# A change to a kernel

A Trainium2 kernel in raw Bass. Each change is traced through the code before it is run; then its result is given, and at the end why.

## The inputs

From the reference program:

~~~python
kernel_name = 'mk_flamingo_gated_d2_seqx_r8_1b9f37'
~~~

The reference program's inputs, by name, type and shape:

~~~text
x: float32 [16, 128, 256]
ctx_1024: float32 [16, 128, 128]
mask_BxS2_bf1: bool [16, 128]
g_xattn: float32 [2]
g_ffn: float32 [2]
L0_xattn_Wq: float32 [256, 2048]
L0_xattn_Wk: float32 [128, 2048]
L0_xattn_Wv: float32 [128, 2048]
L0_xattn_Wo: float32 [2048, 256]
L0_xattn_gq: float32 [128]
L0_xattn_gk: float32 [128]
L0_ffn_gate_W_packed: int32 [2048, 128]
L0_ffn_gate_scales: float32 [2048, 8]
L0_ffn_up_W_packed: int32 [2048, 128]
L0_ffn_up_scales: float32 [2048, 8]
L0_ffn_down_W_packed: int32 [256, 1024]
L0_ffn_down_scales: float32 [256, 64]
L1_xattn_Wq: float32 [256, 2048]
L1_xattn_Wk: float32 [128, 1024]
L1_xattn_Wv: float32 [128, 1024]
L1_xattn_Wo: float32 [2048, 256]
L1_ffn_W_router: float32 [8, 256]
L1_ffn_W_sgate: float32 [1, 256]
L1_ffn_Ws_gate_up: float32 [256, 1408]
L1_ffn_Ws_down: float32 [704, 256]
L1_ffn_We_gate_up: float32 [8, 256, 352]
L1_ffn_We_down: float32 [8, 176, 256]
~~~

## The kernel

This version passes the check below. Parts that the changes do not touch are left out, as marked.

~~~python
from contextlib import ExitStack
import concourse.bass as bass
from concourse import mybir
F32 = mybir.dt.float32
F32R = mybir.dt.float32r
I32 = mybir.dt.int32
U8 = mybir.dt.uint8
F8 = mybir.dt.float8e3
ALU = mybir.AluOpType
ACT = mybir.ActivationFunctionType
AX = mybir.AxisListType
P = 128
B = 16
D = 256
KD = D // P
H = 16
GB = 4
G = B // GB
N = GB * P
QH = 4
NQ = H // QH
EPS = 1e-5
MASKED = -float(2 ** 100)
SKV = 8
# ... lines 25 to 27 left out
NF0 = 2048
def f32(ap):
    return ap.bitcast(F32)
class Core:
    def __init__(self, nc, ctx):
        self.nc, self.ctx = nc, ctx
        self.x = self.sb("x_sb", [P, B, D])
        self.ident = self.sb("ident", [P, P])
        self.gates = self.sb("gates", [P, 4])
        self.half = self.sb("half", [P, 16])
        self.bn, self.mv, self.rstd = self.sb("bn", [P, GB, 6]), self.sb("mv", [P, 7, GB]), self.sb("rstd", [P, GB])
        self.bank = [ctx.enter_context(nc.psum_tensor(f"bank{i}", [P, N], F32)) for i in range(8)]
        self.sems = []
        self.x_loaded = self.sem("x_loaded_first"), self.sem("x_loaded_rest")
    def sem(self, name):
        self.sems.append(self.nc.alloc_semaphore(name))
        return self.sems[-1]
    def recycle_semaphores(self, kept):
        self.nc.clear_and_free_semaphores([s for s in self.sems if s not in kept])
        self.sems = list(kept)
        self.nc.all_engine_barrier()
    def sb(self, name, shape, dt=F32):
        return self.ctx.enter_context(self.nc.sbuf_tensor(name, shape, dt))
    def two_views(self, name, shape, ctx):
        offset = (self.nc.sbuf_base + 31) // 32 * 32
        rounded = ctx.enter_context(self.nc.sbuf_tensor(f"{name}_lo", shape, F32R))
        return self.nc.alloc_sbuf_tensor_at(f"{name}_raw", shape, F32, offset=offset), rounded
def three_pass(nc, out, w, x, start, stop):
    nc.tensor.matmul(out, w[0], x[0], start=start, stop=False)
    nc.tensor.matmul(out, w[0], x[1], start=False, stop=False)
    return nc.tensor.matmul(out, w[1], x[0], start=False, stop=stop)
class TokenNorm:
    def __init__(self, nc, core, name, tiles=None):
        self.nc, self.core = nc, core
        self.bn, self.mv, self.rstd = tiles or (core.bn, core.mv, core.rstd)
        self.stats_ready, self.halves_ready, self.moments_ready, self.rstd_ready = self.sems = [
            core.sem(f"{n}_{name}") for n in ("stats_ready", "halves_ready", "moments_ready", "rstd_ready")]
    def statistics(self, dve, m):
        for b in range(GB):
            self.batch_statistics(m, b)
        self.moments(dve, m)
    def batch_statistics(self, m, b):
        self.nc.vector.bn_stats(self.bn[:, b, :], flat(self.core.x[:, bass.ds(m * GB + b, 1), :])).then_inc(self.stats_ready, 1)
    def moments(self, dve, m):
        nc, bn, mv = self.nc, self.bn, self.mv
        mean_e, dev_e, mean_o, dev_o = (bn[:, :, k] for k in (1, 2, 4, 5))
        dve.wait_ge(self.stats_ready, m * GB + GB)
        nc.vector.tensor_tensor(mv[:, 2, :], mean_e, mean_o, ALU.add)
        nc.vector.tensor_tensor(mv[:, 3, :], mean_e, mean_o, ALU.subtract)
        nc.vector.tensor_tensor(mv[:, 4, :], dev_e, dev_o, ALU.add).then_inc(self.halves_ready, 1)
        dve.wait_ge(self.halves_ready, m * 2 + 1)
        nc.vector.tensor_scalar(mv[:, 0, :], mv[:, 2, :], 0.5, None, ALU.mult)
        nc.vector.scalar_tensor_tensor(out=mv[:, 5, :], in0=mv[:, 3, :], scalar=0.25, in1=mv[:, 3, :], op0=ALU.mult, op1=ALU.mult)
        nc.vector.tensor_scalar(mv[:, 6, :], mv[:, 4, :], 1.0 / D, EPS, ALU.mult, ALU.add).then_inc(self.halves_ready, 1)
        dve.wait_ge(self.halves_ready, m * 2 + 2)
        nc.vector.tensor_tensor(mv[:, 1, :], mv[:, 6, :], mv[:, 5, :], ALU.add).then_inc(self.moments_ready, 1)
    def root(self, pool, m):
        pool.wait_ge(self.moments_ready, m + 1)
        self.nc.gpsimd.tensor_tensor(self.rstd[:, :], self.mv[:, 1, :], self.core.half[:, 0:GB], ALU.pow).then_inc(self.rstd_ready, 1)
    def normalise(self, dve, m, xn, ready):
        for b in range(GB):
            self.normalise_batch(dve, m, b, xn, ready)
    def normalise_batch(self, dve, m, b, xn, ready):
        if b == 0:
            dve.wait_ge(self.rstd_ready, m + 1)
        last = self.nc.vector.tensor_scalar(xn[:, b, :], flat(self.core.x[:, bass.ds(m * GB + b, 1), :]), self.mv[:, 0, b:b + 1],
                                            self.rstd[:, b:b + 1], ALU.subtract, ALU.mult)
        if b == GB - 1:
            last.then_inc(ready, 1)
def credit(name):
    return {"k_summed": 2, "pc_ready": 1, "out_read": 1}.get(name, 0)
def flat(ap):
    return ap.rearrange("p a b -> p (a b)")
class EarlyWeights:
    def __init__(self, nc, core, offset, a):
# ... lines 103 to 111 stand in the diff
        sp.dma_start(self.v[:, :], a["L1_xattn_Wv"]).then_inc(self.loaded["v"], 16)
# ... lines 113 to 118 stand in the diff
            region = self.rows_in[e * REGION:(e + 1) * REGION].rearrange("(n p) w -> p n w", p=P)
            sp.dma_start(region, blank[:, :].unsqueeze(1).to_broadcast([P, REGION // P, PAY])).then_inc(sent, 16)
        sp.wait_ge(sent, 16 * E)
class SecondWeights:
    PER = {"UV": SKV // 4, "UK": SKV // 4, "UC": G, "UQ": H // 2, "UO": H // 2, "UM": H // 2}
    RELEASED = {"UO": "products_split", "UM": "products_split"}
    def __init__(self, nc, core, a, w, early, ctx):
        def sb(name, shape, dt=F32):
            return ctx.enter_context(nc.sbuf_tensor(f"{name}_p1", shape, dt))
# ... lines 128 to 139 stand in the diff
        scores = [name for _, name, *_ in order].index("S")
        early = [(name, i) for _, name, i, _ in order[:scores] if name in self.PER]
        self.banks = {unit: (0, 1, 4, 5, 6, 7)[n % 6] if unit in early else n % 2 for n, unit in enumerate(self.units)}
        self.count = {}
        for unit in self.units:
            kind = unit[0] in self.RELEASED
            self.count[unit] = 1 + sum((u[0] in self.RELEASED) == kind for u in self.count)
        self.early_products = sum(u[0] in self.RELEASED for u in early)
        self.products = sum(u[0] in self.RELEASED for u in self.units)
    def bank(self, name, i):
# ... lines 150 to 156 stand in the diff
    def made(self, engine, unit):
        engine.wait_ge(self.products_split if unit[0] in self.RELEASED else self.copied, self.count[unit])
    def tensor_step(self, pe, name, i):
        nc, core, out = self.nc, self.core, self.bank(name, i)
        for unit in reversed(self.units[:self.units.index((name, i))]):
            if self.banks[unit] == self.banks[(name, i)]:
                self.made(pe, unit)
                break
        if name == "UO":
            if i == 0:
                pe.wait_ge(self.early.loaded["o"], 16)
            if i % 4 == 0:
                self.made(pe, ("UV", i // 4))
            for h in (2 * i, 2 * i + 1):
                last = nc.tensor.matmul(out[:, h % 2 * D:(h % 2 + 1) * D], self.v_t[:, h * SKV // H, :], self.early.o[:, h, :], start=True, stop=True)
        elif name == "UM":
            if i % 4 == 0:
                self.made(pe, ("UK", i // 4))
            self.made(pe, ("UQ", i))
            for a in range(4):
                h, k = divmod(4 * i + a, KD)
# ... lines 178 to 188 stand in the diff
                    source = (self.early.v if name == "UV" else self.early.k)[:, n * P:(n + 1) * P]
                last = nc.tensor.transpose(out[:, a * P:(a + 1) * P], source, core.ident[:, :])
        last.then_inc(self.filled, 1)
    def product(self, name, i, part, bank):
        if name == "UO":
            return flat(self.w["vo"][part][:, 2 * i:2 * i + 2, :]), bank[:, :]
        return (self.w["q"][part].rearrange("p k (h c) -> p h k c", c=P)[:, 2 * i:2 * i + 2, :, :],
                bank[:, :].rearrange("p (h k c) -> p h k c", h=2, k=KD))
    def scalar_step(self, act, name, i):
        nc, bank = self.nc, self.bank(name, i)
        act.wait_ge(self.filled, self.units.index((name, i)) + 1)
        if name in self.RELEASED:
            target, source = self.product(name, i, 0, bank)
            nc.scalar.activation(target, source, ACT.Copy).then_inc(self.products_hi, 1)
            return
        if name == "UQ":
            target = self.q_t[:, 2 * i:2 * i + 2, :, :].rearrange("p h k c -> p (h k c)")
        elif name == "UC":
            target = self.w["ctx_t"][:, i * N:(i + 1) * N]
        else:
            target = flat((self.v_t if name == "UV" else self.k_t)[:, 4 * i:4 * i + 4, :])
        nc.scalar.activation(target, bank[:, :], ACT.Copy).then_inc(self.copied, 1)
    def vector_step(self, dve, name, i):
        nc, w = self.nc, self.w
        if name == "MB":
            dve.wait_ge(self.loaded_m, 32)
            nc.vector.tensor_scalar(w["bias"][:, :], self.maskrow[:, :], 1.0, -MASKED, ALU.subtract, ALU.mult)
            nc.vector.tensor_copy(w["mask_col"][:, :], self.maskcol8[:, :])
        elif name in self.RELEASED:
            dve.wait_ge(self.products_hi, self.count[(name, i)])
            bank = self.bank(name, i)
            (hi, _), (lo, source) = (self.product(name, i, part, bank) for part in range(2))
            nc.vector.tensor_tensor(lo, source, f32(hi), ALU.subtract).then_inc(self.products_split, 1)
def quad_order(j):
    text = """
        K0 S1 Kc0 X0 EX0 Sm1 W0 R0 Kq0 K1 K2 W1 Rp0 K3 EX1 Kc1 Kq1 Kc2 Kr0 Kc3 X1 T0 R1 Th0 Kq2 S2 Kr1 Tl0 Kq3
        Q0 C0 Rp1 T1 Q1 Kr2 S3 Qv0 Kr3 Sm2 Ch0 KN0 QT0 Cl0 Th1 Qv1 KH0 Qq0 W2 EX2 Sm3 QTc0 Tl1 Q2 R2 Qr0 EX3 C1
        Rp2 Qq1 QT1 Qv2 Q3 Ch1 R3 Qr1 T2 QTc1 Cl1 Qv3 Qq2 Qr2 KT0 Th2 KH1 Tl2 CT0 KTc0 W3 KH2 KT1 Rp3 QT2 C2 Qq3
        KH3 LNA0 KTc1 E0 QTc2 Ch2 E1 T3 KT2 Th3 KTc2 KT3 KTc3 Qp0 Qp1 Qp2 Cl2 QT3 Tl3 QTc3 LNB0 C3 Qr3 Ch3
        CT1 Cl3 Qp3 CN0 S4 Sm4"""
    only = {"LNA": 2, "LNB": 2, "X": 3, "CT": 2, "CN": NQ - 1, "E": NQ}
    order = []
    for word in text.split():
        name, i = word.rstrip("01234"), int(word[-1])
        if only.get(name, j) == j:
            order.append((name, i % GB, j + i // GB))
    return order
def second_order():
    early = {(0, 0): "LA0", (0, 1): "LA1", (0, 2): "PL0", (0, 3): "E0 E1", (1, 0): "NA0", (1, 1): "NA1", (1, 2): "LB0", (1, 3): "LB1", (2, 0): "LB2",
             (2, 1): "LB3", (2, 2): "X0 X1", (3, 1): "CM0"}
    late = {(0, 0): "RQ1", (0, 1): "RK0 LA2 LA3", (0, 2): "PL1", (0, 3): "SC0", (1, 0): "LM0 SC1", (1, 1): "NA2 NA3 SC2", (1, 2): "NM0 SC3",
            (1, 3): "NB0 NB1", (2, 0): "NB2 NB3", (2, 1): "NX0 NX1", (2, 3): "RT0 RL0", (3, 1): "RS0", (3, 2): "RQ0", (3, 3): "CN0"}
    early_last = {(0, 2): "PL0", (0, 3): "E0 E1", (1, 0): "NA0", (1, 1): "NA3"}
    late_last = {(0, 0): "RQ1", (0, 1): "RK0", (0, 2): "PL1", (0, 3): "SC0", (1, 0): "NA1 NA2 SC1", (1, 1): "NM0 SC2", (1, 2): "NB0 NB1 SC3",
                 (1, 3): "NB2 NB3", (2, 0): "NX0 NX1", (2, 1): "RT0 RL0", (2, 2): "RS0", (2, 3): "RQ0"}
    final = """
        T0 Th0 Tl0 W0 EX1 S2 R1 Rp1 Sm2 C0 Ch0 Cl0 EA2 RQ1
        T1 Th1 Tl1 W1 EX2 S3 R2 Rp2 Sm3 SH0 C1 Ch1 Cl1 EA3 RK0
# ... lines 247 to 253 stand in the diff
        group, j = divmod(k + i // GB - 1, NQ)
        if k + i // GB < G * NQ:
            order.extend((group, name, i % GB, j + 1) for name in names.split())
    def project(i, k):
        group, j = divmod(k - 1, NQ)
        if k < G * NQ:
            order.extend((group, name, i, j) for name in ("Q", "Qc"))
    def beside(words, g, routed):
        for word in words.split():
            name, i = word[:-1], int(word[-1])
            if name in ROUTE:
                if routed >= 0:
                    order.append((routed + 1, name, i, NQ - 1))
            elif name in NEXT:
                if g + 1 < G:
                    order.append((g, name, i, NQ - 1))
            elif g:
                order.append((g - 1, name, i, NQ))
    for word in start.split():
        if word[:-1] in PREPARE:
            order.append((0, word[:-1], int(word[-1]), 0))
        elif word[0] == "Q":
            project(int(word[-1]), 0)
        else:
            beside(word, -1, -1)
    heads("S Sm EA EX", 0, 0)
    heads("S Sm EA", 1, 0)
    beside("CM0 CN0", -1, -1)
    heads("R Rp", 0, 0)
    project(0, 1)
    project(1, 1)
    order.extend((0, "UM", i, 0) for i in (6, 7))
    for k in range(G * NQ - 1):
        g, q = divmod(k, NQ)
        routed = g - 1 if q else g - 2
        for i in range(GB):
            ahead, behind = ((early_last, late_last) if g == G - 1 else (early, late))
            heads("T Th Tl", i, k)
            beside(ahead.get((q, i), ""), g, routed)
            if k:
                heads("W", i, k)
            heads("EX", i + 1, k)
            heads("S", i + 2, k)
            heads("R Rp", i + 1, k)
            heads("Sm", i + 2, k)
            heads("C Ch Cl", i, k)
            beside(" ".join(w for w in behind.get((q, i), "").split() if w[:-1] != "SC"), g, routed)
            beside(" ".join(w for w in behind.get((q, i), "").split() if w[:-1] == "SC"), g, g - 2)
            heads("EA", i + 2, k)
            project(*((i + 2, k + 1) if i < 2 else (i - 2, k + 2)))
            if (k, i) == (1, 0):
                order.append((0, "SR", 0, NQ - 1))
    for word in final.split():
        name, i = word.rstrip("0123456789"), int(word[-1])
        if name in ROUTE:
            order.append((G - 1, name, i, NQ - 1))
        elif name in ("SH", "XF", "WB", "E"):
            order.append((G - 1, name, i, NQ))
        else:
            heads(name, i, G * NQ - 1)
    return order
ROUTE = ("SR", "NA", "NM", "NB", "NX", "RT", "RL", "RS", "RQ", "RK", "PL", "SC")
NEXT = ("LNA", "LNB", "LA", "LM", "LB", "X", "CT", "CM", "CN")
PROJ = ("K", "Kc", "Kq", "Kr", "KN", "KH", "KT", "KTc", "Q", "Qc", "Qv", "Qq", "Qr", "Qp", "QT", "QTc")
WEIGHTS = ("WK", "WQ", "VT", "VTc", "VO", "VOc")
PREPARE = ("UV", "UK", "UC", "UO", "UQ", "UM", "MB")
RING = ("X", "CT", "K", "Q", "KT", "QT", "SR", "NX", "RT", "RK", "XF", "VT", "VO")
DRAINED = {"Kc": "K", "Qc": "Q", "Qv": "Q", "KTc": "KT", "QTc": "QT", "RL": "RT", "PL": "RK", "VTc": "VT", "VOc": "VO"}
def orders_of():
    def each(j, *names):
        return [(name, i, j) for i in range(4) for name in names]
    pre = NQ - 1
    def listed(text):
        return [(word.rstrip("0123"), int(word[-1]), pre) for word in text.split()]
    start = listed("""
        WK0 CT0 CT1 LNA0 K0 Kc0 K1 Kc1 Kq0 LNB0 Kr0 K2 Kc2 Kq1 Kr1 K3 Kc3 Kq2 Kr2 WQ0 X0 X1 Kq3 Kr3 KN0 KH0 KH1 KH2 KH3 WK1 WQ1 VT0 VTc0 VT1 VTc1
# ... lines 330 to 347 left out
def attention(nc, core, block, layer, w, a, gate_up, norm, norm_after, packed, router, prep):
    L = layer
    ctx_dram = a["ctx_1024"]
    with ExitStack() as ctx:
        def sb(name, shape, dt=F32):
            return ctx.enter_context(nc.sbuf_tensor(f"{name}_a{L}", shape, dt))
# ... lines 354 to 356 left out
        def sem(name):
            if name not in sems:
                sems[name] = core.sem(f"{name}_a{L}")
            return sems[name]
        q = sb("q", [P, 2, QH, N])
# ... lines 362 to 364 left out
        xt = w["xt"] if L == 1 else pair("xt", [P, KD, N])
# ... lines 366 to 412 left out
        if L == 0:
# ... lines 414 to 416 left out
            for part, order in orders.items():
                ring = [s for s in order if s[0] in RING]
                shift = len(ring) % 2 if part == "start" else 0
                rings[part] = ring, {s: (n + shift) % 2 for n, s in enumerate(ring)}
# ... lines 421 to 427 left out
        def walk(emit):
            if L == 0:
# ... lines 430 to 433 left out
                with emit.engine.Fori(1, G - 1) as g:
                    for s in orders["body"]:
                        emit("body", g, *s)
                for s in orders["last"]:
                    emit("last", G - 1, *s)
# ... lines 439 to 447 left out
        def _(sp):
# ... lines 449 to 454 left out
            if L == 0:
# ... lines 456 to 462 left out
                def queries_of(t):
                    sp.dma_start(w["q_raw"][:, :, columns(t)], a["L0_xattn_Wq"].rearrange("(k p) n -> p k n", p=P)[:, :, columns(t)]).then_inc(sem(f"wq_loaded{t}"), 16)
# ... lines 465 to 476 left out
                for m in range(1, G):
# ... lines 478 to 483 left out
            with sp.Fori(1, G) as g:
                sp.wait_ge(sem("cn_ready"), g)
                load(g)
            sp.wait_ge(filled["Q"], 4 * G * NQ)
# ... lines 488 to 492 left out
        def _(pe):
# ... lines 494 to 513 left out
            def step(part, g, name, i, j):
# ... lines 515 to 537 left out
                elif name == "VO":
# ... lines 539 to 541 left out
                    for h in (2 * i, 2 * i + 1):
                        last = nc.tensor.matmul(bank[:, h % 2 * D:(h % 2 + 1) * D], w["v_t"][:, h, :], w["o_raw"][:, h, :], start=True, stop=True)
# ... lines 544 to 611 left out
                elif name == "W":
# ... lines 613 to 621 left out
                    for b in range(GB):
                        last = three_pass(nc, out_of(b), [a[:, (j - 1) % 2, b, i, :] for a in pc], [a[:, hh, :] for a in w["vo"]],
                                          hh == 0 and b % 2 == 0, hh == H - 1 and b % 2 == 1)
                    last.then_inc(sem("w_done"), 1)
                    return
                elif name == "WB":
                    pe.wait_ge(sem("pc_ready"), nth(4, m - 1, i) + credit("pc_ready"))
                    for h in range(QH):
                        last = three_pass(nc, out_of(i), [a[:, (j - 1) % 2, i, h, :] for a in pc], [a[:, H - QH + h, :] for a in w["vo"]],
# ... lines 631 to 639 left out
        def _(act):
            def step(part, g, name, i, j):
# ... lines 642 to 651 left out
                elif name == "SH":
                    act.wait_ge(sem("s_filled"), 4 * G * NQ)
# ... lines 654 to 664 left out
                elif name == "WQ":
                    act.wait_ge(sem(f"wq_loaded{i}"), 16)
                    cols = slice(i * QH * P, (i + 1) * QH * P)
                    nc.scalar.activation(w["q"][0][:, :, cols], w["q_raw"][:, :, cols], ACT.Copy).then_inc(sem("wq_hi"), 1)
                elif name == "VTc":
                    nc.scalar.activation(flat(w["v_t"][:, 4 * i:4 * i + 4, :]), bank[:, :], ACT.Copy).then_inc(sem("vt_copied"), 1)
# ... lines 671 to 716 left out
        def _(dve):
            def step(part, g, name, i, j):
# ... lines 719 to 731 left out
                elif name == "LNA":
                    if L == 0:
                        dve.wait_ge(core.x_loaded[part != "start"], 16 if part == "start" else 16 * (G - 1))
# ... lines 735 to 754 left out
                elif name == "WQ" and i < 2:
                    dve.wait_ge(sem("wq_hi"), i + 1)
                    cols = slice(i * QH * P, (i + 1) * QH * P)
                    nc.vector.tensor_tensor(w["q"][1][:, :, cols], w["q_raw"][:, :, cols], f32(w["q"][0][:, :, cols]), ALU.subtract).then_inc(sem("wq_split"), 1)
# ... lines 759 to 827 left out
                elif name == "E":
                    dve.wait_ge(sem("w_done"), g * H + (H if L == 0 or g < G - 1 else H - QH + 2 * i + 2))
# ... lines 830 to 839 left out
        def _(pool):
            def step(part, g, name, i, j):
# ... lines 842 to 867 left out
                elif name == "WQ" and i >= 2:
                    pool.wait_ge(sem("wq_hi"), i + 1)
                    cols = slice(i * QH * P, (i + 1) * QH * P)
                    nc.gpsimd.tensor_tensor(w["q"][1][:, :, cols], w["q_raw"][:, :, cols], f32(w["q"][0][:, :, cols]), ALU.subtract).then_inc(sem("wq_split"), 1)
# ... lines 872 to 884 left out
        return {"weights_used": (sem("w_done"), G * H - QH + GB), "scores_read": (sem("max_ready"), 4 * G * NQ), "probs_read": (sem("pt_ready"), 4 * G * NQ),
                "context_read": (sem("pc_ready"), 4 * G * NQ + credit("pc_ready")), "sums_read": (sem("out_read"), 2 * G + credit("out_read"))}
def flamingo(nc, a, out):
    with ExitStack() as whole:
        core = Core(nc, whole)
        early, packed = None, None
        shared_space = (nc.sbuf_base + 31) // 32 * 32
        for layer in range(2):
# ... lines 893 to 896 left out
            else:
                whole.enter_context(nc.sbuf_tensor("router_space", [P, ROUTER_SPACE // 4], F32))
                router = Router(nc, core, a, shared_space, early)
            home = (nc.sbuf_base + 31) // 32 * 32
            with ExitStack() as ctx:
                def pair(name, shape):
                    return [ctx.enter_context(nc.sbuf_tensor(f"{name}_{p}{layer}", shape, F32R)) for p in ("hi", "lo")]
                def sb(name, shape, dt=F32):
                    return ctx.enter_context(nc.sbuf_tensor(f"{name}{layer}", shape, dt))
                if layer == 0:
                    w = {"q": pair("wq", [P, KD, H * P]), "vo": pair("wvo", [P, H, D])}
                    w["k"] = pair("wk", [P, H * P])
                    w["gain"] = sb("gain", [P, 1])
                    def raw(name, shape, kilobytes):
                        return nc.alloc_sbuf_tensor_at(f"{name}_raw0", shape, F32, offset=home + 1024 * kilobytes)
                    w["q_raw"], w["o_raw"], w["k_raw"] = raw("wq", [P, KD, H * P], 16), raw("wo", [P, H, D], 48), raw("wk", [P, H * P], 72)
                    w["v_raw"], w["v_t"] = raw("wv", [P, H * P], 32), raw("wvt", [P, H, P], 40)
                else:
                    w = {"vo": pair("wvo", [P, H, D])}
                    gate_up = SharedFront(nc, core, router)
                    w["q"], w["xt"] = pair("wq", [P, KD, H * P]), pair("xt_a", [P, KD, N])
# ... lines 918 to 925 left out
                else:
                    block = ctx.enter_context(nc.Block())
                    with ExitStack() as dead:
                        prep = SecondWeights(nc, core, a, w, early, dead)
                    attended = attention(nc, core, block, layer, w, a, gate_up, norm, norm_ffn, packed, router, prep)
                    routed_feed_forward(nc, core, block, a, out, gate_up, router, home, attended)
            if layer == 0:
                core.recycle_semaphores(norm_ffn.sems + [packed.loaded])
                early = EarlyWeights(nc, core, shared_space, a)
                feed_forward(nc, core, early, norm_ffn, packed)
                core.recycle_semaphores(list(early.loaded.values()))
class PackedWeights:
# ... lines 938 to 940 left out
    def __init__(self, nc, core, a, offset):
        self.nc, self.a = nc, a
        def at(name, shape, dt=F32):
            tile = nc.alloc_sbuf_tensor_at(f"{name}_dq", shape, dt, offset=self.end)
            self.end += 4 * int(shape[1] if len(shape) == 2 else shape[1] * shape[2] * shape[3])
            return tile
        self.end = offset
# ... lines 948 to 950 left out
        self.loaded = core.sem("packed_loaded")
    def load(self, sp):
# ... lines 953 to 955 left out
        for m, name in enumerate(("gate", "up")):
            sp.dma_start(self.words[:, :, m, :], rows(a[f"L0_ffn_{name}_W_packed"])).then_inc(self.loaded, 16)
            sp.dma_start(self.scale_raw[:, m * P:(m + 1) * P].rearrange("p (t c) -> p t c", c=8), rows(a[f"L0_ffn_{name}_scales"])).then_inc(self.loaded, 16)
        for e in range(KD):
            sp.dma_start(self.words[:, :, 2, e * (P // 2):(e + 1) * (P // 2)],
                         a["L0_ffn_down_W_packed"][e * P:(e + 1) * P].rearrange("p (t c) -> p t c", c=P // 2)).then_inc(self.loaded, 16)
        sp.dma_start(self.scale_raw[:, 2 * P:3 * P].rearrange("p (e c) -> p e c", e=KD),
                     a["L0_ffn_down_scales"].rearrange("(e p) c -> p e c", p=P)).then_inc(self.loaded, 16)
    LOADS = 7
class SharedFront:
    def __init__(self, nc, core, router):
        self.nc, self.core, self.router = nc, core, router
        offset = (nc.sbuf_base + 31) // 32 * 32
        def at(name, shape, *kinds):
            tiles = [nc.alloc_sbuf_tensor_at(f"{name}_{view}", shape, dt, offset=self.end) for view, dt in kinds]
            self.end += 4 * shape[1] * shape[2]
            return tiles
        self.end = offset
# ... lines 974 to 976 left out
        self.xt_space = self.end
        self.xt = at("xt", [P, G, KD * N], ("hi", F32R)) + at("xt", [P, G, KD * N], ("lo", F32R))
        self.loaded, self.ws_hi, self.ws_split = core.sem("gate_up_loaded"), core.sem("ws_hi"), core.sem("ws_split")
        self.filled, self.x_hi_ready, self.released = core.sem("x_filled_f1"), core.sem("x_hi_ready_f1"), core.sem("x_released_f1")
    def load(self, dma, a):
        shared = a["L1_ffn_Ws_gate_up"].rearrange("(k c) n -> c k n", c=P)
        for half in range(2):
            dma.dma_start(self.ws_raw[:, :, half * FULL:(half + 1) * FULL], shared[:, :, half * I_SH:half * I_SH + FULL]).then_inc(self.loaded, 16)
            dma.dma_start(self.ws_raw[:, :, 2 * FULL + half * REST:2 * FULL + (half + 1) * REST],
                          shared[:, :, half * I_SH + FULL:(half + 1) * I_SH]).then_inc(self.loaded, 16)
        for k in range(KD):
            dma.dma_start(self.we_raw[:, k, :].rearrange("p (e n) -> p e n", e=E),
                          a["L1_ffn_We_gate_up"][:, k * P:(k + 1) * P, :].rearrange("e c n -> c e n")).then_inc(self.loaded, 16)
    def columns(self, i):
        return [slice(2 * FULL, 2 * I_SH)] if i == SLOTS - 1 else [slice(half * FULL + i * P, half * FULL + (i + 1) * P) for half in range(2)]
    def xt_of(self, part, k, m):
        return self.xt[part][:, m, k * N:(k + 1) * N]
# ... lines 994 to 1003 left out
    def weights_hi(self, act, i):
        if i == 0:
            act.wait_ge(self.loaded, 16 * 6)
        for cols in self.columns(i):
            self.nc.scalar.activation(self.ws[0][:, :, cols], self.ws_raw[:, :, cols], ACT.Copy).then_inc(self.ws_hi, 1)
    def weights_lo(self, dve, i):
        for half, cols in enumerate(self.columns(i)):
# ... lines 1011 to 1013 left out
def feed_forward(nc, core, early, norm, packed):
    NT = NF0 // P
    LAG = 2
    with ExitStack() as ctx:
        def sb(name, shape, dt=F32):
            return ctx.enter_context(nc.sbuf_tensor(f"{name}_f0", shape, dt))
        def pair(name, shape):
            return [sb(f"{name}_{p}", shape, F32R) for p in ("hi", "lo")]
        sems = {}
        def sem(name):
            if name not in sems:
                sems[name] = core.sem(f"{name}_f0")
            return sems[name]
        sb("packed_space", [P, 2 * KD * NF0])
        blank = sb("blank", [P, PAY])
        gu = pair("w_gu", [P, 2, KD, NT * P])
        w_down = pair("w_down", [P, NT, D])
        xt_space = (nc.sbuf_base + 31) // 32 * 32
        xt = pair("xt", [P, G * KD * N])
        def xt_of(part, k, m):
            return xt[part][:, bass.ds((m * KD + k) * N, N)]
        late = 4 * 2 * KD * N
        codes = nc.alloc_sbuf_tensor_at("codes_dq", [P, 2, 2, packed.W], I32, offset=xt_space + late)
        value = nc.alloc_sbuf_tensor_at("value_dq", [P, 2, 2 * packed.W], F32, offset=xt_space + 4 * G * KD * N + late)
        xn = sb("xn", [P, GB, D])
        act_g = sb("act_g", [P, 2, N])
        hid = sb("hid", [P, 2, N])
        hs = pair("hs", [P, LAG + 1, N])
        out_bank, misc, g_bank, u_bank = core.bank[0:2], core.bank[2:4], core.bank[4:6], core.bank[6:8]
        def out_of(b):
            return out_bank[b // 2][:, b % 2 * D:(b % 2 + 1) * D]
        ahead = {3: ["LNA 0"], 5: ["LNB 0"], 7: ["X 0", "X 1"]}
        late = {10: ["LNA 0"], 12: ["LNB 0"], 14: ["X 0", "X 1"]}
        def steps(*words, groups=0):
            return [(word.split()[0], int(word.split()[1]), groups) for word in words]
        def dequantised(i):
            return steps(*([f"CO {i + 4}"] if i + 4 < NT else []), *([f"VA {i + 3}"] if i + 3 < NT else []),
                         *([f"DG {i + 2}", f"DD {i + 2}"] if i + 2 < NT else []))
        def group_order(finish, prepare):
            rest = ["FLUSH 0"] + [f"D {i}" for i in range(NT - LAG, NT)]
            order = []
            for i in range(NT):
                order += steps(f"GU {i}") + (steps(*rest, groups=-1) if finish and i == 0 else [])
                order += steps("E 1", groups=-1) if finish and i == 1 else []
                order += steps(f"A {i}")
                order += steps("E 0", groups=-1) if finish and i == 0 else []
                order += [] if finish else dequantised(i)
                order += steps(f"D {i - LAG}") if i >= LAG else []
                order += steps(*(ahead if finish else late).get(i, []), groups=1) if prepare else []
            return order + (steps(*rest, "E 0", "E 1") if not prepare else [])
        start = steps("SC 0", "CO 0", "VA 0", "LNB 0", "CO 1", "VA 1", "X 0", "X 1", "DG 0", "DD 0", "CO 2", "DG 1", "DD 1", "VA 2", "CO 3") + group_order(False, True)
        orders = {"start": start, "body": group_order(True, True), "last": group_order(True, False)}
        per = {"X": 2, "DG": NT, "DD": NT}
        filled = {n: sem(f"{n.lower()}_filled") for n in per}
        released = {n: sem(f"{n.lower()}_released") for n in filled}
        rings = {}
        for part, order in orders.items():
            ring = [s for s in order if s[0] in per]
            shift = len(ring) % 2 if part == "start" else 0
            rings[part] = ring, {s: (n + shift) % 2 for n, s in enumerate(ring)}
        assert len(rings["body"][0]) % 2 == 0 and rings["start"][0][-2:] == rings["body"][0][-2:]
        def nth(n, m, i):
            return m * n + (i + 1)
        def walk(emit):
            for s in orders["start"]:
                emit("start", 0, *s)
            with emit.engine.Fori(1, G - 1) as g:
                for s in orders["body"]:
                    emit("body", g, *s)
            for s in orders["last"]:
                emit("last", G - 1, *s)
        def wait_past(engine, semaphore, count):
            if not isinstance(count, int) or count > 0:
                engine.wait_ge(semaphore, count)
        with nc.Block() as block:
            @block.sync
            def _(sp):
# ... lines 1091 to 1096 stand in the diff
                    ring, slots = rings[part]
                    k = ring.index(step)
                    if k >= 2 or part != "start":
                        before, gb = (ring, g) if k >= 2 else (rings["body"][0], g - 1)
                        n, i, groups = before[k - 2]
                        pe.wait_ge(released[n], nth(per[n], gb + groups, i))
                    return misc[slots[step]]
                def step(part, g, name, i, groups):
                    m = g + groups
                    if name in per:
                        bank = bank_free(part, g, (name, i, groups))
                    if name == "X":
                        if i == 0:
                            pe.wait_ge(sem("xn_ready"), m + 1)
                        for b in range(GB):
                            last = nc.tensor.transpose(bank[:, b * P:(b + 1) * P], xn[:, b, i * P:(i + 1) * P], core.ident[:, :])
                    elif name == "GU":
                        if i == 0:
                            pe.wait_ge(released["X"], 2 * m + 2)
                        if part == "start":
                            pe.wait_ge(released["DG"], i + 1)
                        for half, (banks, read) in enumerate(((g_bank, "gate_read"), (u_bank, "up_read"))):
                            wait_past(pe, sem(read), m * NT + i - 1)
                            for k in range(KD):
                                last = three_pass(nc, banks[i % 2][:, :], [v[:, half, k, i * P:(i + 1) * P] for v in gu],
                                                  [xt_of(s, k, m) for s in range(2)], k == 0, k == KD - 1)
                        last.then_inc(sem("up_filled"), 1)
                        return
                    elif name == "DG":
                        pe.wait_ge(sem("value_ready"), 2 * i + 2)
                        for c in range(4):
                            last = nc.tensor.transpose(bank[:, c * P:(c + 1) * P], value[:, i % 2, c * P:(c + 1) * P], core.ident[:, :])
                    elif name == "DD":
                        for c in range(KD):
                            last = nc.tensor.transpose(bank[:, c * P:(c + 1) * P], value[:, i % 2, (4 + c) * P:(5 + c) * P], core.ident[:, :])
                    elif name == "D":
                        pe.wait_ge(sem("h_ready"), m * NT + i + 1)
                        if part == "start":
                            pe.wait_ge(released["DD"], i + 1)
                        if i == 0:
                            wait_past(pe, sem("out_read"), 2 * m)
                        for b in range(GB):
                            last = three_pass(nc, out_of(b), [v[:, i % (LAG + 1), b * P:(b + 1) * P] for v in hs], [v[:, i, :] for v in w_down],
                                              i == 0 and b % 2 == 0, i == NT - 1 and b % 2 == 1)
                        last.then_inc(sem("down_done"), 1)
                        return
                    else:
                        return
                    last.then_inc(filled[name], 1)
                step.engine = pe
                walk(step)
            @block.scalar
            def _(act):
                def split_hi(m, i):
                    act.wait_ge(sem("up_read"), m * NT + i + 1)
                    nc.scalar.activation(hs[0][:, i % (LAG + 1), :], hid[:, i % 2, :], ACT.Copy).then_inc(sem("h_hi_ready"), 1)
                def step(part, g, name, i, groups):
                    m = g + groups
                    bank = misc[rings[part][1][(name, i, groups)]] if name in per else None
                    if name == "X":
                        act.wait_ge(filled[name], nth(2, m, i))
                        nc.scalar.activation(xt_of(0, i, m), bank[:, :], ACT.Copy).then_inc(sem("x_hi_ready"), 1)
                    elif name == "DG":
                        act.wait_ge(filled["DG"], i + 1)
                        nc.scalar.activation(gu[0][:, :, :, i * P:(i + 1) * P], bank[:, :].rearrange("p (s k n) -> p s k n", s=2, k=KD),
                                             ACT.Copy).then_inc(sem("dg_hi_ready"), 1)
                    elif name == "DD":
                        act.wait_ge(filled["DD"], i + 1)
                        nc.scalar.activation(w_down[0][:, i, :], bank[:, 0:D], ACT.Copy).then_inc(sem("dd_hi_ready"), 1)
                    elif name == "A":
                        act.wait_ge(sem("up_filled"), m * NT + i + 1)
                        nc.scalar.activation(act_g[:, i % 2, :], g_bank[i % 2][:, :], ACT.Gelu_apprx_tanh).then_inc(sem("gate_read"), 1)
                        if i:
                            split_hi(m, i - 1)
                    elif name == "FLUSH":
                        split_hi(m, NT - 1)
# ... lines 1173 to 1175 left out
            def _(dve):
                def split_lo(m, i):
                    dve.wait_ge(sem("h_hi_ready"), m * NT + i + 1)
                    s = i % (LAG + 1)
                    nc.vector.tensor_tensor(hs[1][:, s, :], hid[:, i % 2, :], f32(hs[0][:, s, :]), ALU.subtract).then_inc(sem("h_ready"), 1)
                def step(part, g, name, i, groups):
# ... lines 1182 to 1191 left out
                    elif name == "SC":
                        dve.wait_ge(packed.loaded, 16 * packed.LOADS)
# ... lines 1194 to 1218 left out
                    elif name == "A":
                        wait_past(dve, sem("h_ready"), m * NT + max(i - 1, 0))
                        dve.wait_ge(sem("gate_read"), m * NT + i + 1)
# ... lines 1222 to 1224 left out
                    elif name == "FLUSH":
                        split_lo(m, NT - 1)
                    elif name == "E":
                        dve.wait_ge(sem("down_done"), m * NT + NT)
# ... lines 1229 to 1265 left out
class Router:
    def __init__(self, nc, core, a, offset, early):
        self.nc, self.core, self.a, self.end = nc, core, a, offset
        def at(name, shape, dt=F32):
# ... lines 1270 to 1272 left out
            tile = nc.alloc_sbuf_tensor_at(f"{name}_r", shape, dt, offset=self.end)
            self.end += (size + 31) // 32 * 32
            return tile
        def sem(name):
            return core.sem(f"{name}_r")
        self.pay_space = offset
        self.pay = at("pay", [P, B, PAY])
        self.before, self.ones = at("before", [P, P], F32R), at("ones", [P, P], F32R)
# ... lines 1281 to 1285 left out
        self.prod = nc.alloc_sbuf_tensor_at("prod_r", [P, 2, 3, GB * E], F32, offset=above_space)
# ... lines 1287 to 1291 left out
        self.base = at("base", [P, G + 1, E])
# ... lines 1293 to 1295 left out
        self.tokens = at("tokens", [P, KD, N])
        self.raw = nc.alloc_sbuf_tensor_at("raw_r", [P, D], F32, offset=self.scratch)
        assert self.end <= offset + ROUTER_SPACE
        self.rows_in = early.rows_in
        self.loaded, self.normed = sem("loaded"), sem("normed")
# ... lines 1301 to 1306 left out
    def load(self, sp):
        sp.dma_start(self.raw[0:1, :], self.a["L1_ffn_W_sgate"]).then_inc(self.loaded, 16)
        sp.dma_start(self.raw[1:NF, :], self.a["L1_ffn_W_router"]).then_inc(self.loaded, 16)
    def tensor_step(self, pe, name, m, i, bank):
        nc = self.nc
        if name == "SR":
            pe.wait_ge(self.loaded, 32)
# ... lines 1314 to 1422 left out
        nc, before, tri, base = self.nc, self.before, self.tri, self.base
# ... lines 1424 to 1444 left out
def routed_feed_forward(nc, core, block, a, out_dram, gate_up, router, home, attended):
    sems = {}
    def sem(name):
        if name not in sems:
            sems[name] = core.sem(f"{name}_f1")
        return sems[name]
    def at(name, offset, shape, dt=F32):
        return nc.alloc_sbuf_tensor_at(f"{name}_f1", shape, dt, offset=offset)
    ws, we_raw, we_lo = gate_up.ws, gate_up.we_raw, gate_up.we_lo
    xt_space, xt_of = gate_up.xt_space, gate_up.xt_of
# ... lines 1455 to 1457 left out
    hid = at("hid", ds_space + 4 * SLOTS * D, [P, 2, N])
# ... lines 1459 to 1469 left out
    hs = [behind(f"hs_{n}", [P, 3, N], F32R) for n in ("hi", "lo")]
    act_space = free[0]
    act_g = behind("act_g", [P, 2, N])
    assert free[0] <= nc.sbuf_usable_end
    ds = [at("ds_hi", router.end, [P, SLOTS, D], F32R), ds_lo]
    expert_f, first, local, expert_i, row_i = [at(n, router.scratch + 160 * k, [P, 40], t) for k, (n, t) in enumerate(
# ... lines 1476 to 1478 left out
    lo_space = xt_space + 4 * G * KD * N
    xs_raw, y_sb = at("xs_raw", xt_space, [P, 3, PAY]), at("y_sb", xt_space + 4 * KD * N, [P, 3, D])
    e_act, e_hid = at("e_act", act_space, [P, 2, I_MOE]), at("e_hid", act_space + 2 * 4 * I_MOE, [P, 2, P + STACK])
    xs = [at(f"xs_{n}", lo_space + 2048 * k, [P, 2, KD * P], F32R) for k, n in enumerate(("hi", "lo"))]
    ht = [at(f"ht_{n}", lo_space + 4096 + 2048 * k, [P, 2, 2 * P], F32R) for k, n in enumerate(("hi", "lo"))]
    de_flat = [v[:, :, :, :].rearrange("p c e d -> p c (e d)") for v in de]
    y_tok = [at(f"y_tok{k}", space, [P, 2, GB, 2 * D]) for k, space in enumerate((router.pay_space, home))]
    y_tok = [y_tok[m // 2][:, m % 2, :, :] for m in range(G)]
# ... lines 1487 to 1490 left out
    LAST = G - 1
# ... lines 1492 to 1545 left out
    for s in range(AHEAD + 1, G * SLOTS):
# ... lines 1547 to 1564 left out
    def _(sp):
# ... lines 1566 to 1572 left out
        sp.wait_ge(sem("up_filled"), 4)
# ... lines 1574 to 1577 left out
        sp.wait_ge(sem("up_filled"), SLOTS)
# ... lines 1579 to 1591 left out
        sp.wait_ge(filled["X"], 2 * G)
        for m in range(G):
# ... lines 1594 to 1601 left out
        for half in range(2):
            sp.wait_ge(sem("out_freed"), 2 * G - 1 + half)
            store(LAST * GB + 2 * half, 2)
        sp.wait_ge(sem("stored"), 16 * (G + 1))
    @block.tensor
    def _(pe):
        def ring_bank(step):
# ... lines 1609 to 1612 left out
            else:
                pe.wait_ge(router.released["RK"], G - 1)
# ... lines 1615 to 1617 left out
        for step in order:
# ... lines 1619 to 1624 left out
            elif name == "GU":
# ... lines 1626 to 1638 left out
                for half, (bank, cols) in enumerate(zip((g_bank[s % 2], u_bank[s % 2]), gate_up.columns(i))):
# ... lines 1640 to 1644 left out
                last.then_inc(sem("up_filled"), 1)
# ... lines 1646 to 1692 left out
            elif name == "HT":
# ... lines 1694 to 1697 left out
                for c, rows in enumerate((P, STACK)):
# ... lines 1699 to 1711 left out
    def _(act):
# ... lines 1713 to 1716 left out
        for step in order:
# ... lines 1718 to 1738 left out
            elif name == "A":
                s, = arg
                r = width(s % SLOTS)
                act.wait_ge(sem("up_filled"), s + 1)
# ... lines 1743 to 1773 left out
    def _(dve):
# ... lines 1775 to 1781 left out
        def table():
# ... lines 1783 to 1786 left out
            chained(nc.vector.tensor_tensor(n, base[:, G, :], base[:, 0, :], ALU.subtract))
# ... lines 1788 to 1806 left out
        for step in order:
# ... lines 1808 to 1843 left out
            elif name == "E":
# ... lines 1845 to 1849 left out
                if m == LAST:
                    dve.wait_ge(sem("combined"), G)
# ... lines 1852 to 1907 left out
_INS = ["x", "ctx_1024", "mask_BxS2_bf1", "g_xattn", "g_ffn",
        "L0_xattn_Wq", "L0_xattn_Wk", "L0_xattn_Wv", "L0_xattn_Wo", "L0_xattn_gq", "L0_xattn_gk",
        "L0_ffn_gate_W_packed", "L0_ffn_gate_scales", "L0_ffn_up_W_packed", "L0_ffn_up_scales",
        "L0_ffn_down_W_packed", "L0_ffn_down_scales", "L1_xattn_Wq", "L1_xattn_Wk", "L1_xattn_Wv", "L1_xattn_Wo",
# ... lines 1912 to 1928 left out
~~~

## The check

Each version is built for the chip and then run in the instruction-level simulator with its race detector on. The run must end, and the outputs must be finite and agree with the reference within bounds. A version can fail by a data race, a semaphore race, a deadlock, NaN or inf, wrong values, a read of memory that it has not written, or a refusal by the build. The simulator fills memory that was never written with NaN and refuses most reads of bytes that still belong to an earlier tile. The race detector takes semaphore waits and drains, with what follows from them, as order. Queue order serves between TensorE's matmuls and transposes, except in the row-tile case below; on another engine it does not order a compute instruction's write after an earlier compute instruction's read, whatever the distance. It also counts as data races, when nothing orders them, two engines on one PSUM bank and 32-partition quadrant, reads included; two matmuls from different row tiles of one tiling mode into one bank and quadrant; and two Pool instructions in which different Q7 cores both read or both write the same 16 partitions, the cores being counted from each operand's start partition. A wait on an engine's compute instruction covers its earlier compute instructions. Most reads of SBUF or PSUM bytes last written under another tensor's name are refused, padding included.

## Change 1, to the kernel above

~~~diff
--- before.py
+++ after.py
@@ -103,9 +103,10 @@
         def at(name, shape, first):
             return nc.alloc_sbuf_tensor_at(name, shape, F32, offset=offset + 4 * first)
         self.v, self.k, self.o = at("v_early", [P, SKV * P], 0), at("k_early", [P, SKV * P], SKV * P), at("o_early", [P, H, D], 2 * SKV * P)
+        self.k_space = offset + 4 * SKV * P
         self.ctx = at("ctx_early", [P, B, P], 2 * SKV * P + H * D)
-        self.loaded = {n: core.sem(f"{n}_early_loaded") for n in "vkoc"}
-        self.a = a
+        self.loaded = {n: core.sem(f"{n}_early_loaded") for n in "vkocq"}
+        self.a, self.nc = a, nc
         self.rows_in = nc.dram_tensor("rows_in", (E * REGION, PAY), F32, kind="Internal").ap()
     def load(self, sp):
         a = self.a
@@ -113,6 +114,11 @@
         sp.dma_start(self.k[:, :], a["L1_xattn_Wk"]).then_inc(self.loaded["k"], 16)
         sp.dma_start(self.ctx[:, :, :], a["ctx_1024"].rearrange("b s c -> s b c")).then_inc(self.loaded["c"], 16)
         sp.dma_start(self.o[:, :, :], a["L1_xattn_Wo"].rearrange("(h d) e -> d h e", d=P)).then_inc(self.loaded["o"], 16)
+    def load_queries(self, sp, offsets):
+        self.q = [self.nc.alloc_sbuf_tensor_at(f"q_early{k}", [P, H * P], F32, offset=offset) for k, offset in enumerate(offsets)]
+        self.q_end = offsets[-1] + 4 * H * P
+        for k in range(KD):
+            sp.dma_start(self.q[k][:, :], self.a["L1_xattn_Wq"][k * P:(k + 1) * P]).then_inc(self.loaded["q"], 16)
     def blank_rows(self, sp, blank, made, sent):
         sp.wait_ge(made, 2)
         for e in range(E):
@@ -128,12 +134,12 @@
         def sem(name):
             return core.sem(f"{name}_p1")
         self.nc, self.core, self.a, self.w, self.early = nc, core, a, w, early
-        self.q_raw = sb("q_raw", [P, KD, H * P])
-        self.v_t = sb("v_t", [P, SKV, P])
+        self.v_t = nc.alloc_sbuf_tensor_at("v_t_p1", [P, SKV, P], F32, offset=early.k_space)
+        self.k_t = sb("k_t", [P, SKV, P])
+        sb("queries_space", [P, (early.q_end - nc.sbuf_base + 3) // 4])
         self.q_t = sb("q_t", [P, H, KD, P])
-        self.k_t = sb("k_t", [P, SKV, P])
         self.maskrow, self.maskcol8 = sb("maskrow", [P, B * P], U8), sb("maskcol8", [P, B], U8)
-        self.loaded_q, self.loaded_m = sem("loaded_q"), sem("loaded_m")
+        self.loaded_m = sem("loaded_m")
         self.filled, self.products_hi, self.products_split, self.copied = (sem(n) for n in ("unit_filled", "products_hi", "products_split", "transposes_copied"))
     def place(self, order):
         self.units = [(name, i) for _, name, i, _ in order if name in self.PER]
@@ -150,7 +156,6 @@
         return self.core.bank[self.banks[(name, i)]]
     def load(self, sp):
         nc, a = self.nc, self.a
-        sp.dma_start(self.q_raw[:, :, :], a["L1_xattn_Wq"].rearrange("(k p) n -> p k n", p=P)).then_inc(self.loaded_q, 16)
         sp.dma_start(self.maskrow[:, :], a["mask_BxS2_bf1"].rearrange("b s -> (b s)").partition_broadcast(P)).then_inc(self.loaded_m, 16)
         with nc.allow_non_contiguous_dma("2 KB of mask, transposed"):
             sp.dma_start(self.maskcol8[:, :], a["mask_BxS2_bf1"].rearrange("b s -> s b")).then_inc(self.loaded_m, 16)
@@ -178,11 +183,11 @@
                 last = nc.tensor.matmul(out[:, a * P:(a + 1) * P], self.q_t[:, h, k, :], self.k_t[:, h * SKV // H, :], start=True, stop=True)
         else:
             if i == 0:
-                pe.wait_ge(self.loaded_q if name == "UQ" else self.early.loaded[{"UV": "v", "UK": "k", "UC": "c"}[name]], 16)
+                pe.wait_ge(self.early.loaded[{"UV": "v", "UK": "k", "UC": "c", "UQ": "q"}[name]], 32 if name == "UQ" else 16)
             for a in range(4):
                 n = 4 * i + a
                 if name == "UQ":
-                    source = self.q_raw[:, n % KD, n // KD * P:(n // KD + 1) * P]
+                    source = self.early.q[n % KD][:, n // KD * P:(n // KD + 1) * P]
                 elif name == "UC":
                     source = self.early.ctx[:, n, :]
                 else:
@@ -247,7 +252,7 @@
         T2 Th2 Tl2 PL0 W2 EX3 R3 Rp3 SH1 C2 Ch2 Cl2 SH2 XF0 WB0
         T3 Th3 Tl3 W3 SH3 WB1 C3 Ch3 Cl3 WB2 SH4 XF1 WB3 SH5 PL1 E0 E1"""
     start = """
-        LNA0 UV0 UV1 UK0 UK1 UC0 UC1 LB0 LB1 LB2 LB3 UC2 UC3 UO0 UO1 X0 UO2 X1 UO3 UO4 UQ0 UO5 UQ1 UO6 UQ2 UO7 MB0 UQ3
+        LNA0 UK0 UK1 UV0 UV1 UC0 UC1 LB0 LB1 LB2 LB3 UC2 UC3 UO0 UO1 X0 UO2 X1 UO3 UO4 UQ0 UO5 UQ1 UO6 UQ2 UO7 MB0 UQ3
         UM0 UQ4 UM1 UQ5 UM2 UQ6 UM3 Q0 UQ7 UM4 Q1 UM5 Q2 Q3"""
     order = []
     def heads(names, i, k):
@@ -1091,6 +1096,8 @@
                 sp.wait_ge(sem("value_ready"), 2 * NT)
                 early.load(sp)
                 early.blank_rows(sp, blank, sem("blank_made"), sem("blanks_sent"))
+                sp.wait_ge(sem("up_filled"), 2 * NT)
+                early.load_queries(sp, [xt_space, xt_space + 4 * G * KD * N])
             @block.tensor
             def _(pe):
                 def bank_free(part, g, step):
~~~

### Trace

1. Hunks, in order.
 - `EarlyWeights`: stores `k_space` (the `k_early` bytes), adds semaphore `q`, keeps `nc`.
 - `load_queries`: two tensors `q_early0/1`, [P, 2048] F32 (8192 bytes per partition), two DMAs, semaphore `q` += 16 each.
 - `SecondWeights`: drops `q_raw` and `loaded_q`; `v_t` moves onto `early.k_space`; `k_t` becomes the first stack allocation, then `queries_space`, `q_t`, masks.
 - `load`: the old Wq DMA goes.
 - `tensor_step`: UQ waits for `q` >= 32 and reads `early.q[n % KD]`.
 - `start`: UK0 UK1 now precede UV0 UV1.
 - Feed-forward SP: waits `up_filled` >= 2 * NT, then loads at `xt_space` and `xt_space + 4 * G * KD * N`.

2. Does the DMA overwrite `xt` while it is needed? `xt_of` starts at (m * KD + k) * N floats, so group 0 is bytes 0 to 4096 and group 1 is 4096 to 8192 of each half. `q_early0` covers 0 to 8192 of hi, and `q_early1` the same of lo. `up_filled` rises once per GU, on its last matmul; NT = 16, so 32 means GU 15 of group 1 is complete. Matmuls complete in order, and GU had waited `released["X"]`, so the writers are behind it too. The later X writes (groups 2 and 3) start at byte 8192. Nothing collides here.

3. What of `codes` and `value`? Both lie at `late = 4 * 2 * KD * N` = 8192 past each half's start, beyond the query bytes, and SP has already waited `value_ready` >= 2 * NT. Disjoint.

4. Does the count of semaphore `q` hold across the recycle? `recycle_semaphores(list(early.loaded.values()))` keeps it, as `loaded` now has "vkocq". Two increments of 16 share one semaphore, and the only wait is for the full total 32. The Trainium skill's DMA page warns about intermediate values of shared counts; the full sum leaves no such gap. Data: `q_early{k}` holds rows k * P onward of Wq; UQ takes n % KD and head n // KD, the same element as the old `q_raw[:, k, ...]`. Values are right. The removed `loaded_q` has no printed wait left.

5. Is `k_early` dead before `v_t` is written over it? Units start UK0, UK1, UV0, UV1. The ACT copy for UV0 waits `filled` >= `units.index + 1` = 3, which comes after UK0 and UK1, the only readers of `k_early`. UO then waits `made(pe, ("UV", i // 4))` and reads bytes last written as `v_t_p1`. Size SKV * P * 4 = 4096 on both. `v_t` lives until UO7, as `early.o` does beside it. Router writes into that part of `pay` are in left-out lines; nothing printed touches it so early. The printed part closes.

6. Reordering: UK copied before UV. `self.copied` counts are recomputed from `place`, with ACT following the same order. Banks for early units are (0, 1, 4, 5, 6, 7)[n % 6], and each unit waits for the previous occupant. UK and UV both belong to the copied kind, so counts stay consistent.

7. Now the allocation. `SecondWeights` is built inside `with ExitStack() as dead:`, which ends before `attention(...)`. Attention's buffers therefore reuse the bytes from the same stack base. Before the change the dead order was `q_raw` 0 to 16384, `v_t` to 20480, `q_t` to 36864, `k_t` 36864 to 40960. After it, `alloc_sbuf_tensor_at` is used for `v_t`, so `k_t` takes base + 0 to 4096.

8. What does attention place at base + 0? The first printed allocation in it is `q = sb("q", [P, 2, QH, N])`, 2 * 4 * 512 * 4 = 16384 bytes. Lines 354 to 356 are left out; they sit between `sb` and `sem`, where `pair` and `sems`, both used later, must be defined. On that reading `q` lies on base + 0 to 16384: one half is 0 to 8192, and each head takes 2048 bytes. Formerly that coincided with `q_raw`, all of whose readers (UQ) end with UQ7; now it coincides with `k_t`.

9. When is `k_t` last read? UM i uses heads 2i and 2i + 1 and `k_t[:, h * SKV // H, :]`, so UM i reads block i, bytes 512 * i to 512 * i + 512. UM6 reads 3072 to 3584, UM7 3584 to 4096. The part of the order before the loop over k ends with `project(0, 1)`, `project(1, 1)`, then `order.extend((0, "UM", i, 0) for i in (6, 7))`.

10. When does `q` get written there? `project(i, 0)` gives (group -1, j = 3) and `project(i, 1)` gives (group 0, j = 0), opposite parities. The exact index in the Qc step is left out, but the leading 2 with `project` running one step of heads ahead is the double buffer. Head 1 of the first half is bytes 2048 to 4096.
 - If j % 2 selects: Q1 of `project(1, 1)` lands on 2048 to 4096, before UM6 and UM7 in the order.
 - If the other parity: Q1 of the start list lands there, before UM5, UM6 and UM7.
 Either way, `k_t` blocks 6 and 7 are overwritten by a copy whose source matmul precedes their reader on PE.

11. Could a wait save it? Qc1 must follow the Q1 matmul, but UM6 and UM7 come after that on PE, so Q1's fill covers neither. Their printed waits are for the bank's previous unit, `("UK", 1)` and `("UQ", i)`; none refers to Qc1, and an order with Qc1 first would spoil the data anyway. Safety would need Qc1 to wait for UM7, and such a wait was not needed with `k_t` at 36864. The Qc lines themselves are not shown.

12. Remaining places. The `queries_space` size is `q_end - sbuf_base`; whether `k_t` and the preceding weights end below `q_early0` depends on ROUTER_SPACE and left-out lines, so that total cannot be formed. UQ operands are F32 SBUF transposed into PSUM, legal as before.

13. Weighing: the DMA timing, semaphore counts and the `v_t` reuse hold. The fault met is a write of attention's `q` by the copying engine against PE's read of `k_t` in UM6 or UM7, two accesses with no wait between them. The detector should name it a data race. If Qc1 lands first, the same read could instead be refused as another tensor's bytes (G), which ranks second because it depends on timing. A pass would require an unseen wait or an unseen allocation ahead of `q`. Forecast: a data race.

Verdict before the run: it fails with a data race (chance of passing: 17 in 100).

### Result

The version read memory that it had not written, or went out of bounds.

~~~text
RuntimeError: Attempt to read data for sbuf tensor k_t_p1 (id: 127) accessed memory that's potentially conflicting with
  - q_a1 (line 358, 
~~~

## Trying a fix

Steps 8 to 11 found it: the cut message names `k_t_p1` (id 127) as read and `q_a1` as conflicting, with line 358 belonging to the latter. `k_t` must outlive UM7 outside `q`; `v_t` ends at UO7, before Q0, so exchanging their places suits both lifetimes.

~~~diff
--- before.py
+++ after.py
@@ -135,6 +135,6 @@
             return core.sem(f"{name}_p1")
         self.nc, self.core, self.a, self.w, self.early = nc, core, a, w, early
-        self.v_t = nc.alloc_sbuf_tensor_at("v_t_p1", [P, SKV, P], F32, offset=early.k_space)
-        self.k_t = sb("k_t", [P, SKV, P])
+        self.k_t = nc.alloc_sbuf_tensor_at("k_t_p1", [P, SKV, P], F32, offset=early.k_space)
+        self.v_t = sb("v_t", [P, SKV, P])
         sb("queries_space", [P, (early.q_end - nc.sbuf_base + 3) // 4])
         self.q_t = sb("q_t", [P, H, KD, P])
~~~

Each UK copy overwrites exactly the 2048 bytes its own four transposes read, after the wait on `filled`. All UO reads of `v_t` precede Q0 on PE, so `q` may follow there. Sizes and stack total stay the same. Two risks remain: an unseen router write into `pay` before UM7, and attention buffers over the moved `q_t` or queries, which the first fault may have hidden. A pass is somewhat more likely than not. Chance of passing: 66 in 100.

The patched version passed the check.

The pass confirms that neither tensor now meets `q` harmfully in the simulator; the patched version was not run on a chip. The patch cures the fault and adds no wait. It gives up a line of the change: `k_t`, not `v_t`, takes the `k_early` bytes, so putting UK before UV is no longer needed for them. Running every UM before head 1's Q steps would be another place to mend.

## Why change 1 failed

The rule is the check's: most reads of SBUF or PSUM bytes last written under another tensor's name are refused, as the read of `k_t` was here. Before the change `k_t` lay at 36864, past the 16384 bytes of `q`, so its late readers needed no wait against the Qc copies. A chip could be harmed too (not run): where Qc1 lands before UM6 or UM7 reads, UM would multiply by query values in place of `k_t`.

The trace in hindsight. Steps 7 to 11 reached the cause. Step 11 has one slip: it lists `("UK", 1)` among the waits of UM6 and UM7, but `if i % 4 == 0` gives that wait to UM4 alone; the conclusion does not rest on it. Step 13 went wrong in ranking. It called the fault a data race and put the refused read second "because it depends on timing". It assumed without checking that the missing wait would be reported before the ownership of the bytes.

Step 10 already held the contrary evidence. On PE, Q1 precedes UM6 and UM7, and the order lists Qc1 right after Q1, so the copy can land before those readers; PE's queue alone does not order it against them. A reader that comes after the copy finds bytes of `q`. If the half that the start list's Q1 fills is the first one, `heads("S Sm EA", 1, 0)` also stands between that Q1 and UM6, and its S should need the queries that Qc1 copied (its lines are not printed). Then PE has already waited for Qc1, step 13's "no wait between them" is false, and the stale read is not a matter of chance.

Step 13 names no second fault; the race it describes is the same overlap, and the patched version shows none.

To carry over. When scratch buffers from a closed allocation scope are reordered, compare each one's last reader with the first write of whatever later lands on its bytes. If program order puts that write before the reader, expect a refused stale read as well as a race.
